# A change to a kernel

A Trainium2 kernel in Tile. Each change is traced through the code before it is run; then its result is given, and at the end why.

## The inputs

The reference program's inputs, by name, type and shape:

~~~text
x: float32 [16, 256, 256]
itok_B_0_6: int32 [16]
L0_cond_down_w: float32 [8, 256, 128]
L0_cond_down_b: float32 [8, 128]
L0_cond_up_w: float32 [8, 128, 256]
L0_cond_up_b: float32 [8, 256]
L0_cond_ln_g: float32 [8, 256]
L0_cond_ln_b: float32 [8, 256]
L0_ffn_gate_w: float32 [256, 8]
L0_ffn_gate_b: float32 [8]
L0_ffn_sh_w1: float32 [256, 1024]
L0_ffn_sh_b1: float32 [1024]
L0_ffn_sh_w2: float32 [1024, 256]
L0_ffn_sh_b2: float32 [256]
L0_ffn_ew1: float32 [8, 256, 1024]
L0_ffn_eb1: float32 [8, 1024]
L0_ffn_ew2: float32 [8, 1024, 256]
L0_ffn_eb2: float32 [8, 256]
~~~

## The kernel

This version passes the check below. Parts that the changes do not touch are left out, as marked.

~~~python
from contextlib import ExitStack
import concourse.bass as bass
import concourse.tile as tile
from concourse import mybir
from concourse.bass import ds
from concourse.masks import make_identity
from concourse._compat import with_exitstack
F32 = mybir.dt.float32
F16 = mybir.dt.float16
BF16 = mybir.dt.bfloat16
I32 = mybir.dt.int32
AF = mybir.ActivationFunctionType
ALU = mybir.AluOpType
AX = mybir.AxisListType
PSUM = bass.MemoryType.PSUM
DRAM = bass.MemoryType.DRAM
P = 128
NB = 16
S = 256
D = 256
FF = 1024
E = 8
NT = NB * S
NTILE = NT // P
NC = FF // P
KC = D // P
BLK = 256
NBLK = (2 * NT + E * (BLK - 1)) // BLK
NDYN = NBLK - E
NV = E * NT + NDYN * BLK
NBUF = 3
GRPS = (4, 4, 4, 4, 4, 4, 4, 4)
G0 = tuple(sum(GRPS[:g]) for g in range(len(GRPS) + 1))
TG = 1024
FILL = [(0, 0, 0, 0)] * 5 + [(1, 2, 2, 2)] * 12 + [(2, 2, 2, 2)] * 3
P0_AT = 9
N_ACT = 8
N_TAB = 4
MANUAL = ('SP',)
SCAT = 2
MID = (1, 3, 5)
O_W1 = 0
O_W2 = 2 * KC * FF
WCOLS = O_W2 + 2 * NC * D
TAILF = 11 + D
EXP_MASK = 0x7F800000
S_BITS = float((127 + 14 + 127) << 23)
R_BITS = float(14 << 23)
LN_EPS = 1e-5
RSQRT_SEED = float(0x5F3759DF)
# ... lines 51 to 66 left out
):
    nc = tc.nc
    keep = ctx.enter_context(tc.tile_pool(name="keep", bufs=1))
    hp = ctx.enter_context(tc.tile_pool(name="hp", bufs=2))
    dp = ctx.enter_context(tc.tile_pool(name="dp", bufs=1, space=DRAM))
    ps_a = ctx.enter_context(tc.tile_pool(name="ps_a", bufs=3, space=PSUM))
    ps_y = ctx.enter_context(tc.tile_pool(name="ps_y", bufs=2, space=PSUM))
    ps_t = ctx.enter_context(tc.tile_pool(name="ps_t", bufs=3, space=PSUM))
    scr = dp.tile([E, P, WCOLS], F16, tag="scr", name="scr")
    scrt = dp.tile([E, P, TAILF], F32, tag="scrt", name="scrt")
    xrow = dp.tile([NT, 2 * D], F16, tag="xrow", name="xrow")
    idx = dp.tile([NV, 1], I32, tag="idx", name="idx")
    yrow = dp.tile([2 * NT + NV, D], F32, tag="yrow", name="yrow")
    def const(shape, dt, name):
        return keep.tile(shape, dt, tag=name, name=name)
    base = const([P, NTILE, D], F32, "base")
    xlnT = const([P, NB, 2, KC, S], F16, "xlnT")
    wsh = const([P, WCOLS], F16, "wsh")
    tsh = const([P, 11], F32, "tsh")
    L = const([P, NTILE, E], F32, "L")
    oh = const([P, 2, NTILE, E], F32, "oh")
    m1 = const([P, NTILE], F32, "m1")
# ... lines 89 to 92 left out
    def pow2_scales(m, s_bits, r_bits):
        n = m.shape[1]
        e = hp.tile([P, n], I32, tag=f"p2e{n}", name=f"p2e{n}")
        nc.vector.tensor_scalar(m, m, 1e-18, None, ALU.max)
        nc.vector.tensor_scalar(e, m.bitcast(I32), EXP_MASK, None, ALU.bitwise_and)
        nc.vector.tensor_scalar(s_bits.bitcast(I32), e, -1.0, S_BITS, ALU.mult, ALU.add)
        nc.vector.tensor_scalar(r_bits.bitcast(I32), e, R_BITS, None, ALU.subtract)
    def allmax(dst, src):
        nc.gpsimd.partition_all_reduce(dst, src, P, bass.bass_isa.ReduceOp.max)
# ... lines 102 to 114 left out
    def x_scales():
        nc.vector.tensor_reduce(amx0[:, 0:1], gb_t[:, 0:16], AX.X, ALU.max, apply_absolute_value=True)
        nc.vector.tensor_reduce(amx0[:, 1:2], gb_t[:, 16:32], AX.X, ALU.max, apply_absolute_value=True)
        nc.vector.tensor_reduce(amx0[:, 2:3], gw32, AX.XY, ALU.max, apply_absolute_value=True)
        allmax(amx, amx0)
        nc.vector.tensor_tensor(hbound, amx[:, 0:1], amx[:, 1:2], ALU.add)
        nc.vector.tensor_scalar(hbound, hbound, 256.0, None, ALU.mult)
        nc.vector.tensor_scalar(mx[:, 0:1], amx[:, 0:1], 16.0, amx[:, 1:2], ALU.mult, ALU.add)
        nc.vector.tensor_copy(mx[:, 1:2], amx[:, 2:3])
        pow2_scales(mx, sx, rx)
        nc.vector.tensor_tensor(rlog, rx[:, 0:1], rx[:, 1:2], ALU.mult)
        nc.vector.tensor_scalar(gw[:, 0], gw32, sx[:, 1:2], None, ALU.mult)
        nc.vector.scalar_tensor_tensor(
            gw[:, 1], gw32, sx[:, 1:2], gw[:, 0], ALU.mult, ALU.subtract
        )
    pooled = []
    def anchor(ins):
        pooled[:] = [getattr(ins, "ins", ins)]
    def rsqrt(pool, r, var):
        V = nc.vector
        t = pool.tile([P, 2], F32, tag="rs_t", name="rs_t")
        a = pool.tile([P, 2], F32, tag="rs_a", name="rs_a")
        ri = r.bitcast(I32)
        V.tensor_scalar(a, var, LN_EPS, None, ALU.add)
        V.tensor_scalar(ri, a.bitcast(I32), 1, None, ALU.logical_shift_right)
        V.tensor_scalar(ri, ri, -1.0, RSQRT_SEED, ALU.mult, ALU.add)
        for _ in range(3):
            V.scalar_tensor_tensor(t, r, -0.5, r, ALU.mult, ALU.mult)
            V.tensor_tensor(t, t, a, ALU.mult)
            V.scalar_tensor_tensor(r, t, 1.5, r, ALU.add, ALU.mult)
    mhalf = const([P, 2], F32, "mhalf")
    nc.gpsimd.memset(mhalf, -0.5)
    half = const([P, 2], F32, "half")
    nc.gpsimd.memset(half, 0.5)
    warm = const([P, 2], F32, "warm")
    def mlp_steps(xin, w, tail, evac, act_hi=False):
        hh = hp.tile([P, 2, NC, BLK], F16, tag="hh", name="hh")
        w1 = w[:, O_W1 : O_W1 + 2 * KC * FF].rearrange("p (l k f) -> p l k f", l=2, k=KC)
        w2 = w[:, O_W2 : O_W2 + 2 * NC * D].rearrange("p (l c d) -> p l c d", l=2, c=NC)
        st = {}
        def g1(c):
            if c % 4 == 0:
                st["h"] = hp.tile([P, 4, BLK], F32, tag="h32", name="h32")
            h32 = st["h"]
            pa = ps_a.tile([P, BLK], F32, tag="pa", name="pa")
            seq = [(wl, xl, k) for k in range(KC) for wl, xl in ((0, 0), (0, 1), (1, 0))]
            for i, (wl, xl, k) in enumerate(seq):
                nc.tensor.matmul(
                    pa,
                    w1[:, wl, k, c * P : (c + 1) * P],
                    xin[:, xl, k, :],
                    start=i == 0,
                    stop=i == len(seq) - 1,
                )
            nc.scalar.activation(
                h32[:, c % 4, :],
                pa,
                AF.Gelu_apprx_tanh,
                bias=tail[:, c : c + 1],
                scale=tail[:, 8:9],
            )
            if c % 4 == 3:
                hi = hh[:, 0, c - 3 : c + 1, :]
                if act_hi:
                    nc.scalar.activation(hi, h32, AF.Copy, scale=tail[:, 9:10])
                else:
                    nc.vector.tensor_scalar(hi, h32, tail[:, 9:10], None, ALU.mult)
                later.append(
                    lambda: nc.vector.scalar_tensor_tensor(
                        hh[:, 1, c - 3 : c + 1, :], h32, tail[:, 9:10], hi,
                        ALU.mult, ALU.subtract,
                    )
                )
        def g2(c):
            if c == 0:
                st["py"] = ps_y.tile([P, 2, D], F32, tag="py", name="py")
            py = st["py"]
            t = c // 4
            seq = [
                (hl, wl, k)
                for k in range((c % 4) * 2, (c % 4) * 2 + 2)
                for hl, wl in ((0, 0), (0, 1), (1, 0))
            ]
            for i, (hl, wl, k) in enumerate(seq):
                mm = nc.tensor.matmul(
                    py[:, t, :],
                    hh[:, hl, k, t * P : (t + 1) * P],
                    w2[:, wl, k, :],
                    start=c % 4 == 0 and i == 0,
                    stop=c % 4 == 3 and i == len(seq) - 1,
                )
                last_mm[:] = [getattr(mm, "ins", mm)]
            if c == 7:
                later.append(lambda: evac(py))
        return g1, g2
# ... lines 210 to 212 left out
    def settle(n):
        for f in later[:n]:
            f()
        del later[:n]
    def unit_steps(unit):
# ... lines 218 to 220 left out
        for c in range(NC):
# ... lines 222 to 225 left out
            if prev is not None:
# ... lines 227 to 229 left out
                if c == NC - 1:
                    settle(9)
                yield
    def run_unit(unit):
        for _ in unit_steps(unit):
            pass
    def flush():
        g2 = pend.pop()
        settle(9)
        for c in range(NC):
            g2(c)
        settle(9)
    def shared_unit(b, act_hi=False):
        def evac(py):
            dst = base[:, 2 * b : 2 * b + 2, :]
            nc.vector.scalar_tensor_tensor(dst, py, tsh[:, 10:11], dst, ALU.mult, ALU.add)
        return mlp_steps(xlnT[:, b], wsh, tsh, evac, act_hi)
    wst = []
    def alloc_wst(pool):
        i = len(wst)
        wst.append(pool.tile([P, WCOLS], F16, tag=f"wst{i}", name=f"wst{i}", bufs=1))
    def prep_half(e, h):
        n = 2056 - 8 * h
        t = wp.tile([P, 2056], F32, tag="wf", name="wf", bufs=2)
        nc.sync.dma_start(t[:, 0:n], ew[e, :, h * 2056 : h * 2056 + n])
        return t
    def prep_load(e):
        return [prep_half(e, h) for h in range(2)]
    class Prep:
        def __init__(self, e, wf):
            self.e, self.wf = e, wf
            self.m0 = wp.tile([P, 3], F32, tag="m0", name="m0")
            self.m = wp.tile([P, 3], F32, tag="m", name="m")
            self.sc = wp.tile([P, 3], F32, tag="sc", name="sc")
            self.rc = wp.tile([P, 3], F32, tag="rc", name="rc")
            self.tl = wp.tile([P, 11], F32, tag="tl", name="tl")
        def square(self, h):
            o = 2 * h
            jk = wp.tile([P, 2048], BF16, tag="jk", name="jk", bufs=1)
            nc.scalar.activation(
                jk, self.wf[h][:, 0:2048], AF.Square, accum_out=self.m0[:, o : o + 1]
            )
        def bmax(self):
            nc.vector.tensor_reduce(
                self.m0[:, 1:2], self.wf[0][:, 2048:2056], AX.X, ALU.max,
                apply_absolute_value=True,
            )
        def root(self, h):
            m0, o = self.m0, 2 * h
            nc.gpsimd.tensor_tensor(m0[:, o : o + 1], m0[:, o : o + 1], half[:, 0:1], ALU.pow)
        def reduce(self, lo, hi):
            allmax(self.m[:, lo:hi], self.m0[:, lo:hi])
        def hscale(self):
            m = self.m
            nc.vector.tensor_scalar(m[:, 1:2], m[:, 0:1], hbound, m[:, 1:2], ALU.mult, ALU.add)
        def scales(self, lo, hi):
            pow2_scales(self.m[:, lo:hi], self.sc[:, lo:hi], self.rc[:, lo:hi])
        def tail1(self, tl):
            nc.vector.tensor_copy(tl[:, 0:8], self.wf[0][:, 2048:2056])
            nc.vector.tensor_tensor(tl[:, 8:9], rx[:, 0:1], self.rc[:, 0:1], ALU.mult)
            nc.vector.tensor_copy(tl[:, 9:10], self.sc[:, 1:2])
        def tail2(self, tl):
            rc = self.rc
            nc.vector.tensor_tensor(tl[:, 10:11], rc[:, 1:2], rc[:, 2:3], ALU.mult)
# ... lines 294 to 309 left out
        def weights(self):
            return wsh if self.e == E else wst[self.e % NBUF]
        def hi(self, h):
            w, o = self.weights(), (O_W1, O_W2)[h]
            nc.scalar.activation(
                w[:, o : o + 2048], self.wf[h][:, 0:2048], AF.Copy,
                scale=self.sc[:, 2 * h : 2 * h + 1],
            )
        def lo(self, h):
            w, o = self.weights(), (O_W1, O_W2)[h]
            nc.vector.scalar_tensor_tensor(
                w[:, o + 2048 : o + 4096], self.wf[h][:, 0:2048],
                self.sc[:, 2 * h : 2 * h + 1], w[:, o : o + 2048], ALU.mult, ALU.subtract,
            )
        def split_steps(self):
            e, tail = self.e, tst[self.e % NBUF]
            nc.vector.tensor_copy(tail[:, 0:11], self.tl)
            nc.sync.dma_start(tail[:, 11 : 11 + D], eb2[e : e + 1, :].partition_broadcast(P))
            for h in range(2):
                self.hi(h)
                yield
                self.lo(h)
                yield
        def steps(self):
            yield from self.scale_steps()
            yield from self.split_steps()
    def run(steps):
        for _ in steps:
            pass
    def store_split(e):
        for o in (O_W1, O_W2):
            nc.sync.dma_start(scr[e, :, o : o + 4096], wst[e % NBUF][:, o : o + 4096])
        nc.sync.dma_start(scrt[e], tst[e % NBUF])
    def adapter_load(ap, b, early=None):
        xt = ap.tile([P, 2, D], F32, tag="xt", name="xt", bufs=5)
        nc.sync.dma_start(xt, x[b * S : (b + 1) * S, :].rearrange("(t p) d -> p t d", p=P))
        xTt = ap.tile([P, KC, S], F32, tag="xTt", name="xTt", bufs=3)
        nc.sync.dma_start(xTt, xT[b])
        if early is not None:
            early()
        pid = nc.sync.value_load(ids_sb[0:1, b : b + 1], min_val=0, max_val=7)
        wa = ap.tile([P, 513], F32, tag="wa", name="wa", bufs=3)
        nc.sync.dma_start(wa, adp[ds(pid, 1)].rearrange("o p f -> (o p) f"))
        rw = ap.tile([P, 3, D], F32, tag="rw", name="rw", bufs=4)
        nc.sync.dma_start(
            rw.rearrange("p r d -> p (r d)"), rows[ds(pid, 1), :].partition_broadcast(P)
        )
        return xt, xTt, wa, rw
    def adapter_x(ap, loaded):
        y, xTt, wa, rw = loaded
        anchor(nc.gpsimd.tensor_tensor(y, y, rw[:, 0:1, :].broadcast_to([P, 2, D]), ALU.add))
        return y, xTt, wa, rw
    def adapter_z(ap, loaded):
        y, xTt, wa, rw = loaded
        pz = ps_t.tile([P, S], F32, tag="pt", name="pz")
        for k in range(KC):
            nc.tensor.matmul(
                pz, wa[:, k * P : (k + 1) * P], xTt[:, k, :], start=k == 0, stop=k == KC - 1
            )
        zT = ap.tile([P, S], F32, tag="zT", name="zT")
        nc.scalar.activation(zT, pz, AF.Relu, bias=wa[:, 512:513])
        return zT
    def adapter_up(loaded, zT):
        wa = loaded[2]
        py = ps_t.tile([P, 2, D], F32, tag="pt", name="pya")
        for t in range(2):
            nc.tensor.matmul(
                py[:, t, :], zT[:, t * P : (t + 1) * P], wa[:, 256:512], start=True, stop=True
            )
        return py
    def adapter_stats(ap, loaded, py):
        y, xTt, wa, rw = loaded
        nc.vector.tensor_tensor(y, py, y, ALU.add)
        st = ap.tile([P, 2, 6], F32, tag="st", name="st")
        mv = ap.tile([P, 2, 2], F32, tag="mv", name="mv")
        for t in range(2):
            nc.vector.bn_stats(st[:, t, :], y[:, t, :])
        for t in range(2):
            nc.vector.bn_aggr(mv[:, t, :], st[:, t, :])
        rstd = ap.tile([P, 2], F32, tag="rstd", name="rstd")
        rsqrt(ap, rstd, mv[:, :, 1])
        return rw, y, mv, rstd
    def adapter_ln(ap, b, st):
        rw, y, mv, rstd = st
        xn = base[:, 2 * b : 2 * b + 2, :]
        for t in range(2):
            nc.vector.scalar_tensor_tensor(
                y[:, t, :], y[:, t, :], mv[:, t, 0:1], rw[:, 1, :], ALU.subtract, ALU.mult
            )
        for t in range(2):
            nc.vector.scalar_tensor_tensor(
                xn[:, t, :], y[:, t, :], rstd[:, t : t + 1], rw[:, 2, :], ALU.mult, ALU.add
            )
        hl = ap.tile([P, 2, 2, D], F16, tag="hl", name="hl")
        nc.scalar.activation(hl[:, :, 0, :], xn, AF.Copy, scale=sx[:, 0:1])
        return xn, hl
    def adapter_lo(b, st):
        xn, hl = st
        nc.vector.scalar_tensor_tensor(
            hl[:, :, 1, :], xn, sx[:, 0:1], hl[:, :, 0, :], ALU.mult, ALU.subtract
        )
        nc.sync.dma_start(
            xrow[b * S : (b + 1) * S, :].rearrange("(t p) f -> p t f", p=P),
            hl.rearrange("p t l d -> p t (l d)"),
        )
    def adapter_T(b, st):
        hl = st[1]
        pt = ps_t.tile([P, 2, KC, S], F16, tag="pt", name="ptx")
        for t in range(2):
            for l in range(2):
                for k in range(KC):
                    nc.tensor.transpose(
                        pt[:, l, k, t * P : (t + 1) * P],
                        hl[:, t, l, k * P : (k + 1) * P],
                        ident,
                    )
        nc.scalar.activation(xlnT[:, b], pt, AF.Copy)
    def gate(b):
        pg = ps_t.tile([P, 2, E], F32, tag="pt", name="pg")
        for t in range(2):
            tok = slice(t * P, (t + 1) * P)
            seq = [(xl, wl, k) for k in range(KC) for xl, wl in ((0, 0), (0, 1), (1, 0))]
            for i, (xl, wl, k) in enumerate(seq):
                nc.tensor.matmul(
                    pg[:, t, :], xlnT[:, b, xl, k, tok], gw[:, wl, k, :],
                    start=i == 0, stop=i == len(seq) - 1,
                )
        nc.vector.scalar_tensor_tensor(
            L[:, 2 * b : 2 * b + 2, :], pg, rlog,
            gateb_b.unsqueeze(1).broadcast_to([P, 2, E]), ALU.mult, ALU.add,
        )
    def iota_f(n, name, base=0, step=1, cm=0, dt=F32):
        ti = const([P, n], I32, name + "_i")
        nc.gpsimd.iota(ti, pattern=[[step, n]], base=base, channel_multiplier=cm)
        if dt is I32:
            return ti
        tf = const([P, n], dt, name)
        nc.vector.tensor_copy(tf, ti)
        return tf
    rev8 = iota_f(E, "rev8", base=E, step=-1)
    vbase = iota_f(E, "vbase", step=NT)
    iota128 = iota_f(P, "iota128", dt=F16)
# ... lines 452 to 456 left out
    nc.vector.memset(ones, 1.0)
    mc = const([P, len(GRPS) + 1, E], F16, "mc")
    nc.vector.memset(mc[:, 0, :], 0.0)
    def route_top(rp, g):
        V = nc.vector
        j0, GRP = G0[g], GRPS[g]
        TJ = [P, GRP, E]
        js = slice(j0, j0 + GRP)
        rev_b = rev8.unsqueeze(1).broadcast_to(TJ)
        def rt(shape, dt, name):
            return rp.tile(shape, dt, tag=name, name=name)
        def first_max(src, m, o):
            i = rt([P, GRP], F32, "imax")
            t = rt(TJ, F32, "fm")
            V.tensor_reduce(m, src, AX.X, ALU.max)
            V.tensor_tensor(t, src, m.unsqueeze(2).broadcast_to(TJ), ALU.is_ge)
            V.tensor_tensor(t, t, rev_b, ALU.mult)
            V.tensor_reduce(i, t, AX.X, ALU.max)
            V.tensor_tensor(o, rev_b, i.unsqueeze(2).broadcast_to(TJ), ALU.is_equal)
        Lg = L[:, js, :]
        first_max(Lg, m1[:, js], oh[:, 0, js, :])
        L2 = rt(TJ, F32, "L2")
        V.scalar_tensor_tensor(L2, oh[:, 0, js, :], -3.0e38, Lg, ALU.mult, ALU.add)
        m2 = rt([P, GRP], F32, "m2")
        first_max(L2, m2, oh[:, 1, js, :])
        M = rt(TJ, F16, "M")
        V.tensor_tensor(M, oh[:, 0, js, :], oh[:, 1, js, :], ALU.add)
        ms = rt([P, E], F32, "ms")
        V.tensor_reduce(ms, M.rearrange("p j e -> p e j"), AX.X, ALU.add)
        V.tensor_tensor(mc[:, g + 1, :], mc[:, g, :], ms, ALU.add)
        return M
    def route_slots(rp, g, M):
        V = nc.vector
        j0, GRP = G0[g], GRPS[g]
        TJ = [P, GRP, E]
        js = slice(j0, j0 + GRP)
        def rt(shape, dt, name):
            return rp.tile(shape, dt, tag=name, name=name)
        pr = ps_t.tile(TJ, F32, tag="pt", name="pr")
        nc.tensor.matmul(pr, ltri, M, start=True, stop=False)
        for j in range(GRP - 1):
            n = GRP - 1 - j
            nc.tensor.matmul(
                pr[:, j + 1 :, :], ones, M[:, j : j + 1, :].broadcast_to([P, n, E]),
                start=False, stop=False,
            )
        nc.tensor.matmul(
            pr, ones, mc[:, g : g + 1, :].broadcast_to(TJ), start=False, stop=True
        )
        slot = rt(TJ, F32, "slot")
        V.tensor_tensor(slot, pr, vbase.unsqueeze(1).broadcast_to(TJ), ALU.add)
        t2 = rt([P, 2, GRP, E], F32, "t2")
        V.tensor_tensor(
            t2, oh[:, :, js, :], slot.unsqueeze(1).broadcast_to([P, 2, GRP, E]), ALU.mult
        )
        sl = rt([P, 2, GRP], F32, "sl")
        V.tensor_reduce(sl, t2, AX.X, ALU.add)
        V.tensor_copy(sli[:, :, js], sl)
        todo.extend((c, j) for j in range(j0, j0 + GRP) for c in range(2))
    todo = []
    def scatter_ids(n):
        for _ in range(min(n, len(todo))):
            c, j = todo.pop(0)
            with tc.issue_after(pooled[0]):
                ins = nc.gpsimd.indirect_dma_start(
                    out=idx[:, :],
                    out_offset=bass.IndirectOffsetOnAxis(ap=sli[:, c, j : j + 1], axis=0),
                    in_=tokid[:, c * NTILE + j : c * NTILE + j + 1],
                    in_offset=None,
                )
            apart("isc", ins)
    def apart(group, ins):
        ins = getattr(ins, "ins", ins)
        tc.declare_no_dep(ins, group=group, reason="rows of the scatters differ")
        tc.add_to_no_dep_group(group, ins)
# ... lines 532 to 534 left out
    NTH = NT // BLK
# ... lines 536 to 550 left out
    def block_table(rp):
        V = nc.vector
        def rt(shape, dt, name):
            return rp.tile(shape, dt, tag=name, name=name)
        pc = ps_t.tile([P, E], F32, tag="pt", name="pc")
# ... lines 556 to 602 left out
        pi = ps_t.tile([P, 2, P], F32, tag="pt", name="pi")
# ... lines 604 to 607 left out
        TD = [P, NDYN, E]
# ... lines 609 to 625 left out
    def top2_weights(rp):
        V = nc.vector
        T8 = [P, NTILE, E]
        def rt(shape, name):
            return rp.tile(shape, F32, tag=name, name=name, bufs=1)
# ... lines 631 to 638 left out
        for c in range(2):
            V.tensor_tensor(tmp, ex, oh[:, c], ALU.mult)
            V.tensor_reduce(pv[:, c, :], tmp, AX.X, ALU.add)
            V.tensor_tensor(pv[:, c, :], pv[:, c, :], rs, ALU.mult)
        den = rt([P, NTILE], "den")
        V.tensor_tensor(den, pv[:, 0, :], pv[:, 1, :], ALU.add)
        V.tensor_scalar(den, den, 1e-9, None, ALU.add)
        V.reciprocal(den, den)
        V.tensor_tensor(w1t, pv[:, 0, :], den, ALU.mult)
        V.tensor_tensor(w2t, pv[:, 1, :], den, ALU.mult)
    alloc_wst(keep)
    wp = ctx.enter_context(tc.tile_pool(name="wp", bufs=2))
    with tc.tile_pool(name="ap", bufs=2) as ap, tc.tile_pool(name="rp", bufs=1) as rp:
        fill = rp.tile([P, NV // P], I32, tag="fill", name="fill")
        nc.gpsimd.iota(fill, pattern=[[1, NV // P]], base=2 * NT, channel_multiplier=NV // P)
        def shared_steps():
            for b in range(NB):
                for _ in unit_steps(shared_unit(b, act_hi=b < N_ACT)):
                    yield False
                yield True
        fillers = shared_steps()
        def pump(n):
            scatter_ids(SCAT)
            for _ in range(n):
                next(fillers)
        def whole_unit():
            while not next(fillers, True):
                pass
        preps = iter(())
        def prep(n):
            for _ in range(n):
                next(preps, None)
        ld, zT, py, ys, hl, M = {}, {}, {}, {}, {}, {}
        ET = mybir.EngineType
        MAN = {getattr(ET, n) for n in MANUAL}
        with tc.manual_schedule(engines={ET.SP, ET.PE, ET.DVE, ET.Pool, ET.Activation}):
            nc.scalar.activation(warm, half, AF.Gelu_apprx_tanh)
            nc.sync.dma_start(ids_sb, ids)
            def first():
                nc.sync.dma_start(gb_t, lngb)
                nc.sync.dma_start(gw32, gate_w)
            ld[0] = adapter_load(ap, 0, first)
            wf = [prep_half(E, 0)]
            ld[1] = adapter_load(ap, 1)
            wf.append(prep_half(E, 1))
            nc.sync.dma_start(gateb_b, gate_b.partition_broadcast(P))
            nc.sync.dma_start(idx.rearrange("(p c) o -> p (c o)", p=P), fill)
            ld[2] = adapter_load(ap, 2)
            ld[3] = adapter_load(ap, 3)
            x_scales()
            ld[0] = adapter_x(ap, ld[0])
            zT[0] = adapter_z(ap, ld[0])
            py[0] = adapter_up(ld[0], zT.pop(0))
            pe = Prep(E, wf)
            pe.square(0)
            ys[0] = adapter_stats(ap, ld.pop(0), py.pop(0))
            pe.bmax()
            pe.root(0)
            pe.reduce(0, 2)
            zT[1] = adapter_z(ap, ld[1])
            hl[0] = adapter_ln(ap, 0, ys.pop(0))
            pe.hscale()
            pe.scales(0, 2)
            pe.hi(0)
            py[1] = adapter_up(ld[1], zT.pop(1))
            adapter_lo(0, hl[0])
            adapter_T(0, hl[0])
            ld[1] = adapter_x(ap, ld[1])
            pe.tail1(tsh)
            pe.lo(0)
            pe.square(1)
            ys[1] = adapter_stats(ap, ld.pop(1), py.pop(1))
            pe.root(1)
            pe.reduce(2, 3)
            pe.scales(2, 3)
            pe.tail2(tsh)
            pe.hi(1)
            pe.lo(1)
            ld[2] = adapter_x(ap, ld[2])
        with tc.manual_schedule(engines=MAN):
            for i in range(2, NB + 4):
                f = FILL[i]
                if 3 < i + 2 < NB:
                    ld[i + 2] = adapter_load(ap, i + 2)
                if i + 1 < NB:
                    ld[i + 1] = adapter_x(ap, ld[i + 1])
                if i == P0_AT - 2:
                    prep(99)
                    wf = prep_load(0)
                if i == P0_AT:
                    preps = Prep(0, wf).steps()
                if 0 < i - 2 < NB:
                    adapter_T(i - 2, hl[i - 2])
                pump(f[0])
                if i < NB:
                    zT[i] = adapter_z(ap, ld[i])
                if 0 <= i - 1 < NB:
                    hl[i - 1] = adapter_ln(ap, i - 1, ys.pop(i - 1))
                pump(f[1])
                prep(1)
                if 0 <= i - 2 < NB:
                    gate(i - 2)
                if i < NB:
                    py[i] = adapter_up(ld[i], zT.pop(i))
                if 0 <= i - 1 < NB:
                    adapter_lo(i - 1, hl[i - 1])
                pump(f[2])
                prep(1)
                if i < NB:
                    ys[i] = adapter_stats(ap, ld.pop(i), py.pop(i))
                b = i - 2
                if b >= 0 and 2 * b + 2 in G0:
                    g = G0.index(2 * b + 2) - 1
                    M[g] = route_top(rp, g)
                pump(f[3])
                prep(1)
                b = i - 3
                if b >= 0 and 2 * b + 2 in G0:
                    g = G0.index(2 * b + 2) - 1
                    route_slots(rp, g, M.pop(g))
            scatter_ids(99)
            prep(99)
            nc.sync.dma_start(sb2_b, sb2.partition_broadcast(P))
            block_table(rp)
        with tc.issue_after(counted[0]):
            for _ in range(N_TAB):
                whole_unit()
    cp = ctx.enter_context(tc.tile_pool(name="cp", bufs=3))
    alloc_wst(cp)
    alloc_wst(cp)
    last_gather = []
    def block_gather(s):
        xg = cp.tile([P, 2, 2 * D], F16, tag="xg", name="xg", bufs=4)
        for t in range(2):
            ins = nc.gpsimd.indirect_dma_start(
                out=xg[:, t, :],
                out_offset=None,
                in_=xrow[:, :],
                in_offset=bass.IndirectOffsetOnAxis(ap=gtab[:, t, s : s + 1], axis=0),
            )
        last_gather[:] = [getattr(ins, "ins", ins)]
        return xg
    def block_weights(s):
        q = s - E
        e = nc.sync.value_load(meta[0:1, 0, q : q + 1], min_val=0, max_val=E - 1)
        chg = nc.sync.value_load(meta[0:1, 1, q : q + 1], min_val=0, max_val=1)
        kw = dict(cond=chg, cond_hint=False)
        src = scr[ds(e, 1)].rearrange("o p f -> (o p) f")
        w = wst[s % NBUF]
        nc.sync.dma_start(tst[s % NBUF], scrt[ds(e, 1)].rearrange("o p f -> (o p) f"), **kw)
        for lo in (O_W1, O_W2):
            nc.sync.dma_start(w[:, lo : lo + 4096], src[:, lo : lo + 4096], **kw)
    def block_T(xg):
        pt = ps_t.tile([P, 2, KC, BLK], F16, tag="pt", name="ptg")
        for t in range(2):
            for l in range(2):
                for k in range(KC):
                    o = l * D + k * P
                    nc.tensor.transpose(
                        pt[:, l, k, t * P : (t + 1) * P], xg[:, t, o : o + P], ident
                    )
        xgT = cp.tile([P, 2, KC, BLK], F16, tag="xgT", name="xgT", bufs=2)
        nc.vector.tensor_copy(xgT, pt)
        return xgT
    def block_unit(s, xgT):
        tail = tst[s % NBUF]
        def evac(py):
            ysb = cp.tile([P, 2, D], F32, tag="ysb", name="ysb", bufs=2)
# ... lines 807 to 820 left out
    def combine_load(g):
        yl = wst[g % NBUF].bitcast(F32).rearrange("p (c j d) -> p c j d", c=2, d=D)
        for c in range(2):
            r0 = c * NT + g * TG
            nc.sync.dma_start(
                yl[:, c], yrow[r0 : r0 + TG, :].rearrange("(j p) d -> p j d", p=P)
            )
        return yl
    def combine(b, yl):
        for t in range(2):
            j = 2 * b + t
            for c, w in ((0, w1t), (1, w2t)):
                nc.vector.scalar_tensor_tensor(
                    base[:, j, :], yl[:, c, j % (TG // P), :], w[:, j : j + 1], base[:, j, :],
                    ALU.mult, ALU.add,
                )
        nc.sync.dma_start(
            out[b * S : (b + 1) * S, :].rearrange("(t p) d -> p t d", p=P),
            base[:, 2 * b : 2 * b + 2, :],
        )
    def add_x(b):
        xr = cp.tile([P, 2, D], F32, tag="xr", name="xr", bufs=2)
        nc.sync.dma_start(xr, x[b * S : (b + 1) * S, :].rearrange("(t p) d -> p t d", p=P))
        bb = base[:, 2 * b : 2 * b + 2, :]
        nc.gpsimd.tensor_tensor(bb, bb, xr, ALU.add)
        nc.gpsimd.tensor_tensor(bb, bb, sb2_b.unsqueeze(1).broadcast_to([P, 2, D]), ALU.add)
    with tc.manual_schedule(engines={ET.SP}):
# ... lines 848 to 924 left out
def kernel(**inputs):
# ... lines 926 to 932 left out
    for name, a in _layout(inputs).items():
        a = _np.ascontiguousarray(a)
        arrays[f"in_{name}_dram"] = a
        args.append(
            nc.dram_tensor(
# ... lines 938 to 940 left out
    args.append(nc.dram_tensor("out_0_dram", (NT, D), F32, kind="ExternalOutput").ap())
# ... lines 942 to 946 left out
~~~

## The check

Each version is built for the chip and then run in the instruction-level simulator with its race detector on. The run must end, and the outputs must be finite and agree with the reference within bounds. A version can fail by a data race, a semaphore race, a deadlock, NaN or inf, wrong values, a read of memory that it has not written, or a refusal by the build. The simulator fills memory that was never written with NaN and refuses most reads of bytes that still belong to an earlier tile. Tile gives a tile its slot at its first write; tiles of one tag take their slots in the order in which the code first writes them, while other ready work may be reordered; a deadlock over slots is found when the kernel is built.

## Change 1, to the kernel above

~~~diff
--- before.py
+++ after.py
@@ -32,8 +32,8 @@
 GRPS = (4, 4, 4, 4, 4, 4, 4, 4)
 G0 = tuple(sum(GRPS[:g]) for g in range(len(GRPS) + 1))
 TG = 1024
-FILL = [(0, 0, 0, 0)] * 5 + [(1, 2, 2, 2)] * 12 + [(2, 2, 2, 2)] * 3
-P0_AT = 9
+P0_AT = 5
+RATIO = 1.0
 N_ACT = 8
 N_TAB = 4
 MANUAL = ('SP',)
@@ -130,20 +130,23 @@
     pooled = []
     def anchor(ins):
         pooled[:] = [getattr(ins, "ins", ins)]
-    def rsqrt(pool, r, var):
+    def rsqrt(pool, r, var, n):
         V = nc.vector
-        t = pool.tile([P, 2], F32, tag="rs_t", name="rs_t")
-        a = pool.tile([P, 2], F32, tag="rs_a", name="rs_a")
-        ri = r.bitcast(I32)
+        t = pool.tile([P, n], F32, tag=f"rs_t{n}", name="rs_t")
+        a = pool.tile([P, n], F32, tag=f"rs_a{n}", name="rs_a")
         V.tensor_scalar(a, var, LN_EPS, None, ALU.add)
-        V.tensor_scalar(ri, a.bitcast(I32), 1, None, ALU.logical_shift_right)
-        V.tensor_scalar(ri, ri, -1.0, RSQRT_SEED, ALU.mult, ALU.add)
+        yield
+        V.tensor_scalar(
+            r.bitcast(I32), a.bitcast(I32), -0.5, RSQRT_SEED, ALU.mult, ALU.add
+        )
+        yield
         for _ in range(3):
             V.scalar_tensor_tensor(t, r, -0.5, r, ALU.mult, ALU.mult)
+            yield
             V.tensor_tensor(t, t, a, ALU.mult)
+            yield
             V.scalar_tensor_tensor(r, t, 1.5, r, ALU.add, ALU.mult)
-    mhalf = const([P, 2], F32, "mhalf")
-    nc.gpsimd.memset(mhalf, -0.5)
+            yield
     half = const([P, 2], F32, "half")
     nc.gpsimd.memset(half, 0.5)
     warm = const([P, 2], F32, "warm")
@@ -245,6 +248,7 @@
             nc.vector.scalar_tensor_tensor(dst, py, tsh[:, 10:11], dst, ALU.mult, ALU.add)
         return mlp_steps(xlnT[:, b], wsh, tsh, evac, act_hi)
     wst = []
+    junk = [xlnT[:, NB - 2 : NB].rearrange("p b l k s -> p (b l k s)")]
     def alloc_wst(pool):
         i = len(wst)
         wst.append(pool.tile([P, WCOLS], F16, tag=f"wst{i}", name=f"wst{i}", bufs=1))
@@ -265,9 +269,8 @@
             self.tl = wp.tile([P, 11], F32, tag="tl", name="tl")
         def square(self, h):
             o = 2 * h
-            jk = wp.tile([P, 2048], BF16, tag="jk", name="jk", bufs=1)
             nc.scalar.activation(
-                jk, self.wf[h][:, 0:2048], AF.Square, accum_out=self.m0[:, o : o + 1]
+                junk[0], self.wf[h][:, 0:2048], AF.Square, accum_out=self.m0[:, o : o + 1]
             )
         def bmax(self):
             nc.vector.tensor_reduce(
@@ -341,16 +344,16 @@
             nc.sync.dma_start(scr[e, :, o : o + 4096], wst[e % NBUF][:, o : o + 4096])
         nc.sync.dma_start(scrt[e], tst[e % NBUF])
     def adapter_load(ap, b, early=None):
-        xt = ap.tile([P, 2, D], F32, tag="xt", name="xt", bufs=5)
+        xt = ap.tile([P, 2, D], F32, tag="xt", name="xt", bufs=6)
         nc.sync.dma_start(xt, x[b * S : (b + 1) * S, :].rearrange("(t p) d -> p t d", p=P))
-        xTt = ap.tile([P, KC, S], F32, tag="xTt", name="xTt", bufs=3)
+        xTt = ap.tile([P, KC, S], F32, tag="xTt", name="xTt", bufs=4)
         nc.sync.dma_start(xTt, xT[b])
         if early is not None:
             early()
         pid = nc.sync.value_load(ids_sb[0:1, b : b + 1], min_val=0, max_val=7)
-        wa = ap.tile([P, 513], F32, tag="wa", name="wa", bufs=3)
+        wa = ap.tile([P, 513], F32, tag="wa", name="wa", bufs=4)
         nc.sync.dma_start(wa, adp[ds(pid, 1)].rearrange("o p f -> (o p) f"))
-        rw = ap.tile([P, 3, D], F32, tag="rw", name="rw", bufs=4)
+        rw = ap.tile([P, 3, D], F32, tag="rw", name="rw", bufs=6)
         nc.sync.dma_start(
             rw.rearrange("p r d -> p (r d)"), rows[ds(pid, 1), :].partition_broadcast(P)
         )
@@ -367,8 +370,7 @@
                 pz, wa[:, k * P : (k + 1) * P], xTt[:, k, :], start=k == 0, stop=k == KC - 1
             )
         zT = ap.tile([P, S], F32, tag="zT", name="zT")
-        nc.scalar.activation(zT, pz, AF.Relu, bias=wa[:, 512:513])
-        return zT
+        return zT, lambda: nc.scalar.activation(zT, pz, AF.Relu, bias=wa[:, 512:513])
     def adapter_up(loaded, zT):
         wa = loaded[2]
         py = ps_t.tile([P, 2, D], F32, tag="pt", name="pya")
@@ -377,34 +379,45 @@
                 py[:, t, :], zT[:, t * P : (t + 1) * P], wa[:, 256:512], start=True, stop=True
             )
         return py
-    def adapter_stats(ap, loaded, py):
-        y, xTt, wa, rw = loaded
-        nc.vector.tensor_tensor(y, py, y, ALU.add)
-        st = ap.tile([P, 2, 6], F32, tag="st", name="st")
-        mv = ap.tile([P, 2, 2], F32, tag="mv", name="mv")
-        for t in range(2):
-            nc.vector.bn_stats(st[:, t, :], y[:, t, :])
-        for t in range(2):
-            nc.vector.bn_aggr(mv[:, t, :], st[:, t, :])
-        rstd = ap.tile([P, 2], F32, tag="rstd", name="rstd")
-        rsqrt(ap, rstd, mv[:, :, 1])
-        return rw, y, mv, rstd
-    def adapter_ln(ap, b, st):
+    def adapter_stats(ap, loads, pys):
+        n = len(loads)
+        st = ap.tile([P, 2 * n, 6], F32, tag=f"st{n}", name="st")
+        mv = ap.tile([P, 2 * n, 2], F32, tag=f"mv{n}", name="mv")
+        rstd = ap.tile([P, 2 * n], F32, tag=f"rstd{n}", name="rstd")
+        for i in range(n):
+            y = loads[i][0]
+            nc.vector.tensor_tensor(y, pys[i], y, ALU.add)
+            yield 600
+            for t in range(2):
+                nc.vector.bn_stats(st[:, 2 * i + t, :], y[:, t, :])
+                yield 335
+        for j in range(2 * n):
+            nc.vector.bn_aggr(mv[:, j, :], st[:, j, :])
+            yield
+        yield from rsqrt(ap, rstd, mv[:, :, 1], 2 * n)
+        for i in range(n):
+            y, xTt, wa, rw = loads[i]
+            yield (rw, y, mv[:, 2 * i : 2 * i + 2, :], rstd[:, 2 * i : 2 * i + 2])
+    def adapter_ln(b, st):
         rw, y, mv, rstd = st
         xn = base[:, 2 * b : 2 * b + 2, :]
         for t in range(2):
             nc.vector.scalar_tensor_tensor(
                 y[:, t, :], y[:, t, :], mv[:, t, 0:1], rw[:, 1, :], ALU.subtract, ALU.mult
             )
+            yield 396
         for t in range(2):
             nc.vector.scalar_tensor_tensor(
                 xn[:, t, :], y[:, t, :], rstd[:, t : t + 1], rw[:, 2, :], ALU.mult, ALU.add
             )
+            yield 396
+    def adapter_hi(ap, b):
         hl = ap.tile([P, 2, 2, D], F16, tag="hl", name="hl")
+        xn = base[:, 2 * b : 2 * b + 2, :]
         nc.scalar.activation(hl[:, :, 0, :], xn, AF.Copy, scale=sx[:, 0:1])
-        return xn, hl
-    def adapter_lo(b, st):
-        xn, hl = st
+        return hl
+    def adapter_lo(b, hl):
+        xn = base[:, 2 * b : 2 * b + 2, :]
         nc.vector.scalar_tensor_tensor(
             hl[:, :, 1, :], xn, sx[:, 0:1], hl[:, :, 0, :], ALU.mult, ALU.subtract
         )
@@ -412,8 +425,7 @@
             xrow[b * S : (b + 1) * S, :].rearrange("(t p) f -> p t f", p=P),
             hl.rearrange("p t l d -> p t (l d)"),
         )
-    def adapter_T(b, st):
-        hl = st[1]
+    def adapter_T(b, hl):
         pt = ps_t.tile([P, 2, KC, S], F16, tag="pt", name="ptx")
         for t in range(2):
             for l in range(2):
@@ -423,7 +435,7 @@
                         hl[:, t, l, k * P : (k + 1) * P],
                         ident,
                     )
-        nc.scalar.activation(xlnT[:, b], pt, AF.Copy)
+        return lambda: nc.scalar.activation(xlnT[:, b], pt, AF.Copy)
     def gate(b):
         pg = ps_t.tile([P, 2, E], F32, tag="pt", name="pg")
         for t in range(2):
@@ -434,7 +446,7 @@
                     pg[:, t, :], xlnT[:, b, xl, k, tok], gw[:, wl, k, :],
                     start=i == 0, stop=i == len(seq) - 1,
                 )
-        nc.vector.scalar_tensor_tensor(
+        return lambda: nc.vector.scalar_tensor_tensor(
             L[:, 2 * b : 2 * b + 2, :], pg, rlog,
             gateb_b.unsqueeze(1).broadcast_to([P, 2, E]), ALU.mult, ALU.add,
         )
@@ -469,22 +481,31 @@
             i = rt([P, GRP], F32, "imax")
             t = rt(TJ, F32, "fm")
             V.tensor_reduce(m, src, AX.X, ALU.max)
+            yield
             V.tensor_tensor(t, src, m.unsqueeze(2).broadcast_to(TJ), ALU.is_ge)
+            yield
             V.tensor_tensor(t, t, rev_b, ALU.mult)
+            yield
             V.tensor_reduce(i, t, AX.X, ALU.max)
+            yield
             V.tensor_tensor(o, rev_b, i.unsqueeze(2).broadcast_to(TJ), ALU.is_equal)
+            yield
         Lg = L[:, js, :]
-        first_max(Lg, m1[:, js], oh[:, 0, js, :])
+        yield from first_max(Lg, m1[:, js], oh[:, 0, js, :])
         L2 = rt(TJ, F32, "L2")
         V.scalar_tensor_tensor(L2, oh[:, 0, js, :], -3.0e38, Lg, ALU.mult, ALU.add)
+        yield
         m2 = rt([P, GRP], F32, "m2")
-        first_max(L2, m2, oh[:, 1, js, :])
+        yield from first_max(L2, m2, oh[:, 1, js, :])
         M = rt(TJ, F16, "M")
         V.tensor_tensor(M, oh[:, 0, js, :], oh[:, 1, js, :], ALU.add)
+        yield
         ms = rt([P, E], F32, "ms")
         V.tensor_reduce(ms, M.rearrange("p j e -> p e j"), AX.X, ALU.add)
+        yield
         V.tensor_tensor(mc[:, g + 1, :], mc[:, g, :], ms, ALU.add)
-        return M
+        yield
+        yield M
     def route_slots(rp, g, M):
         V = nc.vector
         j0, GRP = G0[g], GRPS[g]
@@ -505,13 +526,17 @@
         )
         slot = rt(TJ, F32, "slot")
         V.tensor_tensor(slot, pr, vbase.unsqueeze(1).broadcast_to(TJ), ALU.add)
+        yield
         t2 = rt([P, 2, GRP, E], F32, "t2")
         V.tensor_tensor(
             t2, oh[:, :, js, :], slot.unsqueeze(1).broadcast_to([P, 2, GRP, E]), ALU.mult
         )
+        yield
         sl = rt([P, 2, GRP], F32, "sl")
         V.tensor_reduce(sl, t2, AX.X, ALU.add)
+        yield
         V.tensor_copy(sli[:, :, js], sl)
+        yield
         todo.extend((c, j) for j in range(j0, j0 + GRP) for c in range(2))
     todo = []
     def scatter_ids(n):
@@ -649,7 +674,7 @@
     alloc_wst(keep)
     wp = ctx.enter_context(tc.tile_pool(name="wp", bufs=2))
     with tc.tile_pool(name="ap", bufs=2) as ap, tc.tile_pool(name="rp", bufs=1) as rp:
-        fill = rp.tile([P, NV // P], I32, tag="fill", name="fill")
+        fill = xlnT[:, NB - 3].rearrange("p l k s -> p (l k s)").bitcast(I32)[:, 0 : NV // P]
         nc.gpsimd.iota(fill, pattern=[[1, NV // P]], base=2 * NT, channel_multiplier=NV // P)
         def shared_steps():
             for b in range(NB):
@@ -657,21 +682,54 @@
                     yield False
                 yield True
         fillers = shared_steps()
-        def pump(n):
+        clock = {"pe": 0.0, "dve": 0.0}
+        delayed = []
+        def at(k, f):
+            delayed.append([k, f])
+        def substep():
+            next(fillers)
+            clock["pe"] += 650
+            clock["dve"] += 190
             scatter_ids(SCAT)
-            for _ in range(n):
-                next(fillers)
+            for d in list(delayed):
+                d[0] -= 1
+                if d[0] <= 0:
+                    delayed.remove(d)
+                    d[1]()
+        def dve(ns):
+            clock["dve"] += ns
+            while clock["pe"] < clock["dve"] * RATIO:
+                substep()
+        def pe(ns, k=0):
+            clock["pe"] += ns
+            for _ in range(k):
+                substep()
+        def merge(*gens):
+            res = [[] for _ in gens]
+            live = list(range(len(gens)))
+            while live:
+                for g in list(live):
+                    v = next(gens[g], "end")
+                    if v == "end":
+                        live.remove(g)
+                    elif v is None or isinstance(v, int):
+                        dve(v or 75)
+                    else:
+                        res[g].append(v)
+            return res
+        def chain(*gens):
+            for g in gens:
+                yield from g
+        def call(f, ns=75):
+            f()
+            yield ns
         def whole_unit():
             while not next(fillers, True):
                 pass
-        preps = iter(())
-        def prep(n):
-            for _ in range(n):
-                next(preps, None)
-        ld, zT, py, ys, hl, M = {}, {}, {}, {}, {}, {}
         ET = mybir.EngineType
-        MAN = {getattr(ET, n) for n in MANUAL}
-        with tc.manual_schedule(engines={ET.SP, ET.PE, ET.DVE, ET.Pool, ET.Activation}):
+        ALLE = {ET.SP, ET.PE, ET.DVE, ET.Activation}
+        ld, hl, ys = {}, {}, {}
+        with tc.manual_schedule(engines=ALLE | {ET.Pool}):
             nc.scalar.activation(warm, half, AF.Gelu_apprx_tanh)
             nc.sync.dma_start(ids_sb, ids)
             def first():
@@ -686,83 +744,136 @@
             ld[2] = adapter_load(ap, 2)
             ld[3] = adapter_load(ap, 3)
             x_scales()
-            ld[0] = adapter_x(ap, ld[0])
-            zT[0] = adapter_z(ap, ld[0])
-            py[0] = adapter_up(ld[0], zT.pop(0))
-            pe = Prep(E, wf)
-            pe.square(0)
-            ys[0] = adapter_stats(ap, ld.pop(0), py.pop(0))
-            pe.bmax()
-            pe.root(0)
-            pe.reduce(0, 2)
-            zT[1] = adapter_z(ap, ld[1])
-            hl[0] = adapter_ln(ap, 0, ys.pop(0))
-            pe.hscale()
-            pe.scales(0, 2)
-            pe.hi(0)
-            py[1] = adapter_up(ld[1], zT.pop(1))
+            def up(b):
+                z, f = adapter_z(ap, ld[b])
+                f()
+                return adapter_up(ld[b], z)
+            def now(gen):
+                return [v for v in gen if not (v is None or isinstance(v, int))]
+            adapter_x(ap, ld[0])
+            py = up(0)
+            ps = Prep(E, wf)
+            ps.square(0)
+            (ys[0],) = now(adapter_stats(ap, [ld[0]], [py]))
+            ps.bmax()
+            ps.root(0)
+            ps.reduce(0, 2)
+            now(adapter_ln(0, ys.pop(0)))
+            hl[0] = adapter_hi(ap, 0)
+            py = up(1)
+            ps.hscale()
+            ps.scales(0, 2)
+            ps.hi(0)
             adapter_lo(0, hl[0])
-            adapter_T(0, hl[0])
-            ld[1] = adapter_x(ap, ld[1])
-            pe.tail1(tsh)
-            pe.lo(0)
-            pe.square(1)
-            ys[1] = adapter_stats(ap, ld.pop(1), py.pop(1))
-            pe.root(1)
-            pe.reduce(2, 3)
-            pe.scales(2, 3)
-            pe.tail2(tsh)
-            pe.hi(1)
-            pe.lo(1)
-            ld[2] = adapter_x(ap, ld[2])
-        with tc.manual_schedule(engines=MAN):
-            for i in range(2, NB + 4):
-                f = FILL[i]
-                if 3 < i + 2 < NB:
-                    ld[i + 2] = adapter_load(ap, i + 2)
-                if i + 1 < NB:
-                    ld[i + 1] = adapter_x(ap, ld[i + 1])
-                if i == P0_AT - 2:
-                    prep(99)
-                    wf = prep_load(0)
-                if i == P0_AT:
-                    preps = Prep(0, wf).steps()
-                if 0 < i - 2 < NB:
-                    adapter_T(i - 2, hl[i - 2])
-                pump(f[0])
-                if i < NB:
-                    zT[i] = adapter_z(ap, ld[i])
-                if 0 <= i - 1 < NB:
-                    hl[i - 1] = adapter_ln(ap, i - 1, ys.pop(i - 1))
-                pump(f[1])
-                prep(1)
-                if 0 <= i - 2 < NB:
-                    gate(i - 2)
-                if i < NB:
-                    py[i] = adapter_up(ld[i], zT.pop(i))
-                if 0 <= i - 1 < NB:
-                    adapter_lo(i - 1, hl[i - 1])
-                pump(f[2])
-                prep(1)
-                if i < NB:
-                    ys[i] = adapter_stats(ap, ld.pop(i), py.pop(i))
-                b = i - 2
-                if b >= 0 and 2 * b + 2 in G0:
-                    g = G0.index(2 * b + 2) - 1
-                    M[g] = route_top(rp, g)
-                pump(f[3])
-                prep(1)
-                b = i - 3
-                if b >= 0 and 2 * b + 2 in G0:
-                    g = G0.index(2 * b + 2) - 1
-                    route_slots(rp, g, M.pop(g))
+            adapter_T(0, hl[0])()
+            adapter_x(ap, ld[1])
+            ps.tail1(tsh)
+            ps.lo(0)
+            ps.square(1)
+            (ys[1],) = now(adapter_stats(ap, [ld[1]], [py]))
+            ps.root(1)
+            ps.reduce(2, 3)
+            now(adapter_ln(1, ys.pop(1)))
+            hl[1] = adapter_hi(ap, 1)
+            ps.scales(2, 3)
+            ps.tail2(tsh)
+            ps.hi(1)
+            adapter_lo(1, hl[1])
+            ps.lo(1)
+            adapter_x(ap, ld[2])
+            adapter_x(ap, ld[3])
+        with tc.manual_schedule(engines=ALLE):
+            NP = NB // 2
+            lev = []
+            preps = None
+            for p in range(1, NP + 3):
+                top, slots, stats, ln = [], [], [], []
+                if p + 1 < NP:
+                    for b in (2 * p + 2, 2 * p + 3):
+                        ld[b] = adapter_load(ap, b)
+                if p == P0_AT:
+                    preps = Prep(0, prep_load(0)).steps()
+                if p < NP:
+                    zs = []
+                    for b in (2 * p, 2 * p + 1):
+                        z, f = adapter_z(ap, ld[b])
+                        pe(1708, 1)
+                        at(1, f)
+                        zs.append(z)
+                if p == 1:
+                    at(1, adapter_T(1, hl[1]))
+                    pe(856, 1)
+                for f in lev:
+                    f()
+                lev = []
+                g = G0.index(4 * (p - 1)) - 1 if 4 * (p - 1) in G0[1:] and p - 2 < NP else None
+                segs = []
+                if 1 < p and p - 1 < NP:
+                    segs.append(chain(adapter_ln(2 * p - 2, ys[2 * p - 2]), adapter_ln(2 * p - 1, ys[2 * p - 1])))
+                if g is not None:
+                    segs.append(route_top(rp, g))
+                if preps is not None:
+                    segs.append(call(lambda: next(preps, None)))
+                if p < NP:
+                    pys = []
+                    def ups():
+                        for _ in range(6):
+                            yield 0
+                        for i, b in enumerate((2 * p, 2 * p + 1)):
+                            pys.append(adapter_up(ld[b], zs[i]))
+                            pe(1708)
+                            yield 0
+                    segs.append(ups())
+                res = merge(*segs)
+                M = [v for r in res for v in r]
+                if 1 < p and p - 1 < NP:
+                    for b in (2 * p - 2, 2 * p - 1):
+                        hl[b] = adapter_hi(ap, b)
+                segs = []
+                if p < NP:
+                    segs.append(adapter_stats(ap, [ld[2 * p], ld[2 * p + 1]], pys))
+                if g is not None:
+                    segs.append(route_slots(rp, g, M[0]))
+                if 1 < p and p - 1 < NP:
+                    def los():
+                        for _ in range(3):
+                            yield 0
+                        for b in (2 * p - 2, 2 * p - 1):
+                            adapter_lo(b, hl[b])
+                            yield 663
+                    segs.append(los())
+                if preps is not None:
+                    segs.append(call(lambda: next(preps, None)))
+                res = merge(*segs)
+                if p < NP:
+                    ys[2 * p], ys[2 * p + 1] = res[0]
+                if p + 1 < NP:
+                    for b in (2 * p + 2, 2 * p + 3):
+                        adapter_x(ap, ld[b])
+                if preps is not None:
+                    next(preps, None)
+                if p - 1 < NP:
+                    if p > 1:
+                        for b in (2 * p - 2, 2 * p - 1):
+                            at(1, adapter_T(b, hl[b]))
+                            pe(856, 1)
+                    pe(0, 1)
+                    for b in (2 * p - 2, 2 * p - 1):
+                        lev.append(gate(b))
+                        pe(300)
+                if preps is not None:
+                    next(preps, None)
+            while delayed:
+                substep()
+            if preps is not None:
+                run(preps)
             scatter_ids(99)
-            prep(99)
             nc.sync.dma_start(sb2_b, sb2.partition_broadcast(P))
             block_table(rp)
         with tc.issue_after(counted[0]):
             for _ in range(N_TAB):
                 whole_unit()
+    junk[0] = xlnT[:, 0:2].rearrange("p b l k s -> p (b l k s)")
     cp = ctx.enter_context(tc.tile_pool(name="cp", bufs=3))
     alloc_wst(cp)
     alloc_wst(cp)
~~~

### Trace

1. Hunks in order.
- Constants: `FILL` goes, `P0_AT` becomes 5, `RATIO` is new.
- `rsqrt`: generator, width `n`, tags `rs_t{n}`, `rs_a{n}`; shift and seed fused; `mhalf` removed.
- `junk`: view of `xlnT[:, 14:16]` replaces tag `jk` as the output of `square`.
- `adapter_load`: bufs of xt/xTt/wa/rw become 6/4/4/6.
- `adapter_z`, `adapter_T`, `gate`: the reader of the `pt` PSUM tile is returned as a lambda.
- `adapter_stats`, `adapter_ln`: generators, the first over a list of loads; `adapter_hi` split off.
- `route_top`, `route_slots`: yields only.
- `fill`: I32 view of `xlnT[:, 13]`.
- `pump` is replaced by `substep`, `dve`, `pe`, `merge`, `at`.
- Prologue: also finishes `hl[1]` and `adapter_x` of 3.
- Main loop: over pairs `p`, under a manual schedule that now holds PE, DVE and Activation.
- `junk[0]` re-pointed to `xlnT[:, 0:2]`.

2. Shapes. `junk` has 2·2·2·256 = 2048 F16 columns, matching `wf[h][:, 0:2048]`. The elementwise square may overflow F16, but only for weights above 255; the data is not shown. NBLK = (8192+2040)//256 = 39, NDYN = 31, NV/P = (32768+7936)/128 = 318. `xlnT[:, 13]` holds 512 I32, so 318 fits. `iota` writes it before the DMA reads it, and batches 13 to 15 are transposed later, with Tile tracking the overlap.

3. Seed. `a.bitcast(I32)` times -0.5 plus the seed, in fp32, differs from the shifted form only by rounding near 2^30, which three Newton steps remove.

4. Does `merge` accept every yielded value? It tests `v == "end"` on tuples and on the tile `M`. A tuple compares false; how a tile compares, the Trainium skill does not say, and nothing is built on it.

5. Space. Added per partition: xt 2048, xTt 2048, wa about 2052, rw 2·3072, small n=2 tags. Removed: `jk` 4096, `fill` 1272. Net growth is about 7 KiB; the total cannot be formed with lines left out.

6. What does one `substep` advance? `next(fillers)` advances `unit_steps(shared_unit(b))`. `unit_steps` is partly left out. The printed part has a loop over 8 chunks and a `yield`; `g1(c)` reads `xin = xlnT[:, b]`. The passing constants fix the rate. The old loop used `FILL[2..19]`: 12·7 + 3·8 = 108 steps, then 4 whole units. With 16 units, 108 steps make 12 units, so 9 steps per unit (8 False, one True). If the yield sits only under `if prev is not None`, unit 0 costs fewer steps, and the fillers run earlier still. So unit 1 starts by step 10 and unit 2 by step 19. The old first pump came at i=5, after batches 1 to 3 were transposed.

7. Trip p=1, first half. Clocks start at 0.
- `adapter_z(2)`, `pe(1708, 1)`: pe 2358, dve 190, step 1.
- `adapter_z(3)`: pe 4716, dve 380, step 2.
- `at(1, adapter_T(1, ...))`, `pe(856, 1)`: pe 6222, dve 570, step 3. The copy into `xlnT[:, 1]` is traced here, before step 10.
- `g`: 4·0 = 0 is not in `G0[1:]`, so None. The only segment is `ups`.
- `yield 0` gives `dve(v or 75)`, so 8·75 = 600: dve 1170. Two `pe(1708)` give pe 9638. No substep.

8. Trip p=1, second half. `adapter_stats` n=2 costs 2·(600+670) + 4·75 + 11·75 = 3665: dve 4835, below pe. `pe(0, 1)`: step 4, pe 10288, dve 5025. Two gates: pe 10888. Four steps in all.

9. Trip p=2. Two z steps: pe 15604, dve 5405, step 6. First merge: ln 8·396 = 3168, `route_top` 14·75 = 1050, ups 600: dve 10223, pe 19020. Second merge: 3665 + 300 + (225+1326) = 5516: dve 15739. No substeps. Transposes of 2 and 3 plus `pe(0, 1)`: steps 7 to 9, pe 22682+600 = 23282, dve 16309. The copies of 2 and 3 are traced at steps 7 and 8, well ahead of unit 2. A steady trip adds pe about 12394 and dve about 11284, so five steps are pumped for every two batches transposed. The fillers never overtake `xlnT`; that suspicion closes.

10. Does `next(fillers)` run dry? Trips 3 to 7 add 25 steps. Trip 8 keeps only the PE terms of its transposes and gates, trips 9 and 10 have none, and the lead of about 12000 absorbs the DVE cost. About 40 steps are used, out of 144. Five units or so are done, then 4 more, about 9 against 16 before. Whether lines 848 to 924 drain `fillers` is not shown. With `N_TAB` = 4 and 108 steps the old code finished all 16 (`next(fillers, True)` tolerates the end). If nothing drains later, batches 9 to 15 lack the shared expert. The re-pointing of `junk` to batches 0 and 1, away from 14 and 15, fits those still being live afterwards.

11. Slots of `pt` (3), trip p=1: pz2, pz3, ptx1, pya2, pya3, pg0, pg1. The ReLU of pz2 is traced at step 2, before pya2. ptx1 is the third slot. pya2 needs pz2 free, pya3 needs pz3 (ReLU at step 3). pg0 takes ptx1's slot; pg1 needs pya2, read by the stats. No cycle.

12. Trip p=2. pg0 and pg1 are held until `for f in lev: f()`, which follows the z loop. pz4 takes pya3's slot. Its ReLU is queued with `at(1, f)` after the substep, so it fires in the next substep, which comes after the pz5 matmuls are traced. pz5 needs a slot held by pg0, pg1 or pz4. The ReLU of pz4 runs on Activation and needs only pz4, but Activation is in manual order. Ahead of it is the filler work of step 6, traced in that substep before the delayed call: `g1`'s Gelu reads `pa`, whose matmuls follow pz5 on PE. So the ReLU waits behind PE, which waits on pz5.

13. Can pg0 free instead? Its reader is on DVE, traced after step 6. DVE work ahead of it comes from steps 5 and 6. Step 6 is chunk c=5 of unit 0, with `act_hi` true, so `hi` is on Activation. The deferred `lo` from c=3 depends on Gelu and copy of step 4, both before pz5. Unless step 6 puts on DVE something that depends on its own matmuls, the `lev` reads proceed and pz5 gets pg0's slot. At p=2 it clears.

14. Later trips. At five steps per trip, the second z step is step 5p−4: 11, 16, 21, 26, 31; positions in the unit 2, 7, 3, 8, 4. `if c == NC - 1: settle(9)` under `prev` runs `evac(py)` on DVE, which needs that chunk's `g2(7)` matmuls. Step 26 (p=6) is position 8, c=7 of unit 2; prep yields at p≥5 add only 150 per trip, under the lead. There `g2(7)` follows pz13 on PE, and evac precedes the `lev` reads on DVE. pz13 waits for pg8, pg9 or pz12; all three readers wait behind PE work after pz13. That is a cycle. It assumes `prev`'s g2 is called in the left-out lines and nine steps for unit 0.

15. Other slots. `route_slots` takes pr while the second batch's pz and the pya pair hold the three slots: it gets the first pya's, which the stats' first DVE read, traced just before, frees. xt at p: batches 2p−2 to 2p+3, six. Within limits.

16. Weighing. The slot cycle of step 14 is met at build, ahead of the possible wrong values of step 10; space is unknown. Its phase depends on the unseen lines. The forecast is a deadlock found by the build.

Verdict before the run: it deadlocks (chance of passing: 17 in 100).

### Result

The version read memory that it had not written, or went out of bounds.

~~~text
RuntimeError: Attempt to read data for sbuf tensor zT_590 (id: 128) accessed memory that's potentially conflicting with
  - zT_441 (line 372, id: 112)
~~~

## Trying a fix

The message says that a read of `zT_590` (id 128) touched bytes that still conflict with `zT_441` (id 112); line 372 belongs to the latter. The pair loop runs `pe(1708, 1)` before `at(1, f)`, so each ReLU misses its own substep. The first fires in the second batch's substep. The second batch's stays in `delayed`. At p=1 the extra `pe(856, 1)` for `adapter_T(1, ...)` fires it. At p=2 there is none: both merges add no substep, yet `ups()` calls `adapter_up` for batch 5. The matmuls reading its `zT` are traced before the activation that writes it. A repair must place each ReLU before its own `adapter_up`. Registering `f` before its substep does so for every trip and keeps the filler in front. The printed `adapter_T` calls already have that order.

~~~diff
--- before.py
+++ after.py
@@ -798,6 +798,6 @@
                     for b in (2 * p, 2 * p + 1):
                         z, f = adapter_z(ap, ld[b])
+                        at(1, f)
                         pe(1708, 1)
-                        at(1, f)
                         zs.append(z)
                 if p == 1:
~~~

Each `pe(1708, 1)` now runs its filler and then the ReLU, so both `zT` tiles are written before `adapter_up` reads them. The first `pz` slot is also released by an activation that depends only on matmuls ahead of the second `pz`, which removes that slot's wait behind PE work after the second `pz`. The number of substeps stays the same. What remains is hidden behind the first fault: when the `square` calls on `junk` are traced, and whether left-out lines drain `fillers`. Passing is likelier than not. Chance of passing: 80 in 100.

The patched version passed the check.

The run confirms that tracing both ReLUs before `ups()` ends the refused read and that no second fault shows in the check; the patched version was not run on a chip. The patch cures the fault and keeps the pair loop and its pumping. It gives up only one delay: each ReLU is no longer put off to the substep after its own. The slot wait that the forecast says it removes was not tested alone.

## Why change 1 failed

The rule comes from the code and the check: a tile's write must be traced before its read, and most reads of bytes that still belong to an earlier tile are refused. Before the change `adapter_z` issued the ReLU itself, so `zT` was written before `adapter_up` on every trip, whatever the fillers did. On a chip the failing order would multiply stale activations into `py` and give wrong values (not run).

The trace in hindsight. Step 9 held the fact: no substeps in either merge of trip p=2, with dve 10223 below pe after the first. Step 12 held the other half: the ReLU "fires in the next substep". It followed only pz4. No step asked when pz5's ReLU fires relative to `adapter_up(ld[5], zs[1])`. Step 11's "ReLU at step 3" rests on `if p == 1`, which later trips lack.

Step 14's "That is a cycle" did not occur: the failing version was built and reached the simulator, so step 16's "met at build" and the verdict of a deadlock were false. Step 14 assumed step 6's "9 steps per unit", inferred from `FILL`. The printed 650 per `substep` fits the six matmuls of one `g1` or `g2`, so units likely take more steps and the positions are unsound. The patched version keeps the number of substeps and its values agree with the reference, so step 10's missing shared expert is absent too. Step 10's counts ("out of 144", "the old code finished all 16") rest on the same 9 steps per unit and are as unsound.

To carry over. Where a change defers a tile's writer into a callback fired by a counter or clock, find on every loop trip, not only the first, the call that fires it, and check that it comes before the tile's first reader is traced.
